# A change to a kernel

A Trainium2 kernel in raw Bass. Each change is traced through the code before it is run; then its result is given, and at the end why.

## The inputs

From the reference program:

~~~python
kernel_name = 'mk_gnn_preln_d4_gnn_r16_819a9d'
~~~

The reference program's inputs, by name, type and shape:

~~~text
x: float32 [6250, 96]
src: int32 [100000]
dst: int32 [100000]
edge_attr_32: float32 [100000, 32]
edge_type_8: int32 [100000]
L0_gnn_We: float32 [32, 96]
L0_gnn_be: float32 [96]
L0_gnn_W1: float32 [96, 96]
L0_gnn_b1: float32 [96]
L0_gnn_W2: float32 [96, 96]
L0_gnn_b2: float32 [96]
L0_gnn_gamma: float32 [96]
L0_gnn_beta: float32 [96]
L1_gnn_t_emb: float32 [1, 384]
L1_gnn_W1: float32 [96, 96]
L1_gnn_b1: float32 [96]
L1_gnn_W2: float32 [96, 96]
L1_gnn_b2: float32 [96]
L1_gnn_We: float32 [384, 96]
L1_gnn_be: float32 [96]
L2_gnn_weights: float32 [2, 8, 8, 12, 12]
L2_gnn_loop_w: float32 [2, 96, 96]
L2_gnn_bias: float32 [2, 96]
~~~

## The kernel

This version passes the check below. Parts that the changes do not touch are left out, as marked.

~~~python
import concourse.bass as bass
from concourse import mybir
from contextlib import ExitStack
F32, I32 = mybir.dt.float32, mybir.dt.int32
F16, F8, U8 = mybir.dt.float16, mybir.dt.float8e4, mybir.dt.uint8
ALU, ACT = mybir.AluOpType, mybir.ActivationFunctionType
X = mybir.AxisListType.X
P = 128
N, D, E = 6250, 96, 100000
NB = -(-N // P)
LAST = N - (NB - 1) * P
W = NB * D
ED = 32
RELS, BASES = 8, 8
SUB = D // BASES
T_DIM = 384
STEPS = 10
# ... lines 18 to 21 left out
ECP = EC + 1
CH = 71
NCH = EC // CH
assert NCH * CH == EC and NCH % 2 == 1
GT = 8
SLOTS = 4
# ... lines 28 to 33 stand in the diff
BANK = 512
CB = BANK // D
# ... lines 36 to 42 left out
SB = 7
SG = NB // SB
assert SG * SB == NB and SG == 7
GC = SB * P
PG = 2
HALF = GC // 2
PC = PG * GC
RING = 4
MOST = 16
ZS = 64.0
class Count:
    def __init__(self, sem):
        self.sem, self.value, self.kept = sem, 0, []
# ... lines 56 to 58 left out
    def enter(self, i, per):
        self.kept.append((self.value, per))
        self.value = self.value + i * per
        self.at = self.value
    def leave(self, trips):
        before, per = self.kept.pop()
        self.value = before + per * trips
def build(nc, x, src, dst, edge_attr_32, edge_type_8, L0_gnn_We, L0_gnn_be, L0_gnn_W1, L0_gnn_b1,
# ... lines 67 to 69 left out
    with ctx:
        ctx.enter_context(nc.allow_non_contiguous_dma("small weights, transposed on the way"))
        def sb(name, shape, dt=F32):
            return ctx.enter_context(nc.sbuf_tensor(name, shape, dt))
        def sem(name):
            return ctx.enter_context(nc.semaphore(name))
# ... lines 76 to 81 left out
        counts = nc.dram_tensor("edge_counts", (SG, P, NB * GC), U8).ap()
# ... lines 83 to 86 left out
        acc = sb("edge_sums", [P, W])
        tab = sb("own_term", [P, W])
        hT_whole = sb("h_transposed", [P, NB * P])
        hT = hT_whole[0:D, :]
        tile_rows = sb("table_rows_of_tiles", [P, 2 * T], I32)
        row_src, row_rel = tile_rows[:, 0:T], tile_rows[:, T:2 * T]
# ... lines 93 to 100 stand in the diff
        drow = sb("edge_target_row", [P, ECP], I32)
        sloc = sb("edge_source_place", [P, ECP])
        def work(k, dt=F32):
            whole, k = (tab, k) if k < 6 else (hT_whole, k)
            lo = k * ECP if k < 6 else 2 * CH * ED + (k - 6) * ECP
# ... lines 106 to 113 left out
        rows = sb("rows", [P, SLOTS, GT * D])
        flat = rows[:, :, :].rearrange("p s w -> p (s w)")
        low, high = flat[:, 0:ECP].bitcast(I32), flat[:, ECP:2 * ECP].bitcast(I32)
        onehot = sb("onehot", [P, 2, GT * P])
# ... lines 118 to 124 left out
        def bytes_of(a, lo, n, dt):
            size = 2 if dt == F16 else 1 if dt == F8 else 4
# ... lines 127 to 142 stand in the diff
        z = tab[:, :].bitcast(F16).rearrange("p (b f) -> p b f", f=2 * D)
# ... lines 144 to 146 left out
        ones = sb("ones", [P, P])
        before = sb("before", [P, P])
# ... lines 149 to 178 left out
        deg = {"dst": sb("deg_dst", [P, NB]), "src": sb("deg_src", [P, NB])}
# ... lines 180 to 188 left out
        hist_room = onehot[:, :, :].rearrange("p s w -> p (s w)").bitcast(mybir.dt.bfloat16)
        oh_loc = hist_room[:, 0:2 * HC * P].rearrange("p (s c n) -> p s c n", s=2, c=HC)
# ... lines 191 to 197 stand in the diff
        f1 = sb("L3_factor", [P, NB])
        f2 = sb("L3_last_factor", [P, NB])
# ... lines 200 to 205 stand in the diff
        weights_in = sem("weights_in")
# ... lines 207 to 226 left out
        hist_ready = sem("hist_ready")
# ... lines 228 to 241 stand in the diff
        counts_in = [sem(f"counts_in{i}") for i in range(SG)]
# ... lines 243 to 251 left out
        rec_arrived = [sem(f"rec_arrived{i}") for i in range(SLOTS)]
        rec_free = sem("rec_free")
# ... lines 254 to 260 stand in the diff
        eaw_ready = sem("eaw_ready")
# ... lines 262 to 268 stand in the diff
        std_out = sem("std_out")
# ... lines 270 to 297 left out
        def blocks(a, q=None, n=CB):
            v = a[:, :].rearrange("p (b f) -> p b f", f=D)
            return v if q is None else v[:, q * n:min(NB, (q + 1) * n), :]
        def by_node(s, lo=0, hi=NB):
# ... lines 302 to 311 stand in the diff
        @block.sync
        def _(sp):
# ... lines 314 to 317 left out
            sp.dma_start(blocks(xs)[:, 0:NB - 1, :], x[0:(NB - 1) * P, :].rearrange("(b p) f -> p b f", p=P)).then_inc(x_in, 16)
            sp.dma_start(blocks(xs)[0:LAST, NB - 1, :], x[(NB - 1) * P:N, :]).then_inc(x_in, 16)
# ... lines 320 to 325 left out
            for l in range(2):
                for b in range(BASES):
                    to = rw[l][b * SUB:(b + 1) * SUB, :].rearrange("i (r c) -> i r c", r=RELS)[:, :, b * SUB:(b + 1) * SUB]
# ... lines 329 to 354 left out
            for i in range(2):
                sp.wait_ge(scattered[i], 16 * CH * ((NCH + 1 - i) // 2))
            sp.wait_ge(last_scattered, 16)
            with sp.Fori(0, ROUNDS) as it:
                for g in range(SLOTS):
                    sp.wait_ge(rec_free, it * SLOTS + g + 1)
                    sp.dma_start(rec_in[:, g, :, :].rearrange("p t w -> p (t w)"),
                                 rec_dst_rows[:, bass.ds((it * SLOTS + g) * (GT * RW), GT * RW)]).then_inc(rec_arrived[g], 16)
# ... lines 363 to 369 stand in the diff
                sp.wait_ge(table_ready, 2 + k)
# ... lines 371 to 409 left out
        def _(pool):
            made = 0
# ... lines 412 to 433 left out
            at = bass.IndirectOffsetOnAxis
# ... lines 435 to 448 left out
            def gather(g, source, index, width=D):
                for j in range(GT):
                    pool.indirect_dma_start(out=rows[:, g, j * D:(j + 1) * D], out_offset=None, in_=source,
                                            in_offset=at(ap=index(g, j), axis=0)).then_inc(gathered[g], 16)
            pool.wait_ge(table_out, 16)
# ... lines 454 to 460 stand in the diff
                           allow_small_or_imprecise_dtypes=True).then_inc(col_no_made, 1)
            def gather_all(source, first):
                with pool.Fori(0, ROUNDS) as it:
                    for g in range(SLOTS):
                        pool.wait_ge(idx_in[g], (first - ROUNDS + it + 1) * 16)
# ... lines 466 to 495 left out
        def _(act):
# ... lines 497 to 528 left out
            with act.Fori(0, ROUNDS) as it:
                for g in range(SLOTS):
                    G = it * SLOTS + g
                    act.wait_ge(rec_arrived[g], 16 * (it + 1))
                    t0 = G * GT
# ... lines 534 to 566 left out
            nc.scalar.activation(t_sig[:, :], t_row[:, :], ACT.Sigmoid).then_inc(t_act, 1)
# ... lines 568 to 610 stand in the diff
            for l, site in enumerate(("L2a", "L2b")):
                keep_transposed(3 + l)
                for b in range(NB):
                    act.wait_ge(rel_ps[l], b + 1)
                    if b >= 2:
# ... lines 616 to 622 stand in the diff
            with act.If(over_most == 0):
                act.sem_inc(bank_free, SB)
                with act.Fori(0, STEPS) as k:
                    with act.Fori(0, SG) as g:
                        n = k * SG + g
                        act.wait_ge(sums_used, n + 1)
                        for j in range(SB):
                            act.wait_ge(bank_done, n * SB + SB + j + 1)
                            nc.scalar.copy(sums[:, j, :], banks[j][:, 0:2 * D]).then_inc(bank_free, 1)
            with act.Else():
                def put_src(slot, at_col, waits):
# ... lines 634 to 637 left out
                    nc.scalar.copy(stage_pos[:, slot, :], pos_src[:, bass.ds(at_col, CH)]).then_inc(s_staged, 1)
# ... lines 639 to 641 left out
                with act.Fori(0, (NCH - 3) // 2) as i:
                    for slot in range(2):
                        put_src(slot, (2 * i + 2 + slot) * CH, (i + 1) * (16 * CH))
                put_src(0, (NCH - 1) * CH, 16 * CH * ((NCH - 1) // 2))
# ... lines 646 to 654 stand in the diff
                nc.tensor.matmul(pbank[0][:, 0:NB], ones[:, :], cnt[:, :], start=True, stop=True)
                nc.tensor.matmul(pbank[1][:, 0:NB], before[:, :], cnt[:, :], start=True, stop=True)
                nc.tensor.matmul(tbank[0][0:NB, 0:1], cnt[:, :], ones[:, 0:1], start=True, stop=True).then_inc(tot_ready, 1)
# ... lines 658 to 660 left out
                for half in range(2):
                    last = nc.tensor.matmul(part[half][0:1, 0:T // 2], ones[0:NB, 0:1],
                                            tile_ge[:, half * (T // 2):(half + 1) * (T // 2)], start=True, stop=True)
                last.then_inc(off_ready, 1)
            for k in range(2):
                hist = pbank[k][:, 0:NB]
                def count(slot, number, columns, start=False, stop=False):
                    pe.wait_ge(hist_ready, number)
                    for c in range(columns):
                        last = nc.tensor.matmul(hist, oh_loc[:, slot, c, :], oh_blk[:, slot, c, :],
                                                start=start and c == 0, stop=stop)
                    last.then_inc(hist_used, 1)
                count(0, (HS + 1) * k + 1, HC, start=True)
                with pe.Fori(0, HS // 2) as i:
# ... lines 675 to 690 stand in the diff
                    pe.wait_ge(ea_packed, G + 1)
                    for half in range(2):
                        pe.wait_ge(eaT_sb, 2 * G + half + 1)
                        nc.tensor.transpose(tbank[0][:, 0:P], ea_flat[:, half * P:(half + 1) * P],
                                            ident[:, :]).then_inc(eaT_ps, 1)
                        pe.wait_ge(eaT_sb, 2 * G + half + 2)
                        pe.wait_ge(pre_ready, G + 1)
# ... lines 698 to 704 stand in the diff
                    if q >= 2:
                        pe.wait_ge(hT_sb[n], q - 1)
                    for b in range(4 * q, min(NB, 4 * q + 4)):
                        last = nc.tensor.transpose(tbank[q % 2][0:D, (b - 4 * q) * P:(b - 4 * q + 1) * P],
                                                   a[:, b * D:(b + 1) * D], ident[:, :])
                    last.then_inc(hT_ps[n], 1)
# ... lines 711 to 720 left out
            for q in range(NQ):
# ... lines 722 to 724 left out
                for b in range(CB * q, min(NB, CB * q + CB)):
                    last = nc.tensor.transpose(pbank[q % 2][:, (b - CB * q) * D:(b - CB * q + 1) * D],
# ... lines 727 to 729 left out
            for c in range(3):
                last = nc.tensor.matmul(pbank[0][:, 0:D], t_rep[:, c, :], we1[:, c, :], start=(c == 0), stop=(c == 2))
            last.then_inc(t_ps, 1)
            def project(n, w_, tn):
                for q in range(NQ):
# ... lines 735 to 737 left out
                    for b in range(CB * q, min(NB, CB * q + CB)):
# ... lines 739 to 779 stand in the diff
                pe.wait_ge(proj_used[2 + l], NQ)
                for b in range(NB):
# ... lines 782 to 785 left out
                    for half in range(2):
                        last = nc.tensor.matmul(pair[half][:, 0:4 * D], hT[:, b * P:(b + 1) * P],
                                                rw[l][:, half * 4 * D:(half + 1) * 4 * D], start=True, stop=True)
# ... lines 789 to 797 stand in the diff
                pe.sem_inc(slot_free, SG - 1)
                pe.sem_inc(bank_done, SB)
                with pe.Fori(0, STEPS) as k:
                    with pe.Fori(0, SG) as g:
                        n = k * SG + g
                        for c in range(SG):
                            pe.wait_ge(z_ready, k * SG + c + 1)
                            pe.wait_ge(counts_in[c], (n + 1) * 16)
                            for j in range(SB):
# ... lines 807 to 810 left out
                                for i in range(SB):
                                    last = nc.tensor.matmul(banks[j][:, 0:2 * D],
# ... lines 813 to 815 left out
                                if c == SG - 1:
                                    last.then_inc(bank_done, 1)
                            if c < SG - 1:
# ... lines 819 to 825 stand in the diff
            def then(ins):
                chain.step(ins)
                dve.wait_ge(chain.sem, chain.value)
# ... lines 829 to 842 stand in the diff
                    V.bn_stats(stats[:, b, :], xs[:, b * D:(b + 1) * D]).then_inc(dve_step, 1)
                chain.value = chain.value + NB
                dve.wait_ge(dve_step, chain.value)
# ... lines 846 to 848 left out
                dve.wait_ge(dve_step, chain.value)
                V.tensor_scalar(rstd[:, :], mv[:, :, 1], 1e-5, None, ALU.add).then_inc(std_in, 1)
# ... lines 851 to 862 left out
            for key, loc, row in (("src", sloc, srow), ("dst", dloc, drow)):
                then(V.memset(blk[key][:, EC:ECP], 2.0 * NB))
                then(V.memset(loc[:, EC:ECP], 0.0))
                for lo, hi, n in ((0, EC, P), (EC, ECP, ER)):
# ... lines 867 to 871 left out
                    then(V.scalar_tensor_tensor(row[0:n, lo:hi], low[0:n, lo:hi], float(NB), high[0:n, lo:hi],
                                                ALU.mult, ALU.add))
            for lo, hi, n in ((0, EC, P), (EC, ECP, ER)):
# ... lines 875 to 881 stand in the diff
                dve.sem_inc(cnt_ready, 1)
                dve.wait_ge(tot_ready, k + 1)
                then(V.tensor_scalar(totT_i[:, :], tbank[0][0:NB, 0:1], float(P - 1), None, ALU.add))
                then(V.tensor_scalar(totT_i[:, :], totT_i[:, :], 7, None, ALU.logical_shift_right))
                then(V.tensor_scalar(totT[:, :], totT_i[:, :], 1.0, None, ALU.max))
                dve.sem_inc(tilesT_ready, 1)
                then(V.tensor_scalar(tot_i[:, :], pbank[0][:, 0:NB], float(P - 1), None, ALU.add))
                then(V.tensor_scalar(tot_i[:, :], tot_i[:, :], 7, None, ALU.logical_shift_right))
                then(V.tensor_scalar(tot[:, :], tot_i[:, :], 1.0, None, ALU.max))
                then(V.tensor_tensor_scan(ends[:, :], tot[:, :], acc[:, 0:NB], 0.0, ALU.add, ALU.add))
                then(V.tensor_tensor(start[:, :], ends[:, :], tot[:, :], ALU.subtract))
                then(V.scalar_tensor_tensor(start[:, :], start[:, :], float(P), pbank[1][:, 0:NB], ALU.mult, ALU.add))
                then(V.tensor_scalar(start[:, :], start[:, :], -1.0, None, ALU.add))
                dve.wait_ge(endT_ready, k + 1)
                then(V.tensor_copy(endT[:, :], tbank[1][0:NB, 0:1]))
# ... lines 897 to 905 stand in the diff
                    then(V.copy_predicated(pos_f, eq, cum))
                then(V.tensor_copy(low, pos_f))
                then(V.tensor_scalar(high, low, 7, None, ALU.logical_shift_right))
                then(V.tensor_scalar(low, low, P - 1, None, ALU.bitwise_and))
# ... lines 910 to 917 stand in the diff
                        dve.wait_ge(hist_used, used)
# ... lines 919 to 936 left out
            then(V.tensor_copy(deg["dst"][:, :], pbank[0][:, 0:NB]))
            then(V.tensor_copy(deg["src"][:, :], pbank[1][:, 0:NB]))
# ... lines 939 to 972 stand in the diff
                    n = t0 + j + f * T
                    dve.wait_ge(oh_free, n + 1)
                    V.tensor_scalar(cols_oh[j % RING][:, 0:width], col_no[:, 0:width], src_col[:, bass.ds(t0 + j, 1)], None,
# ... lines 976 to 992 stand in the diff
            V.tensor_tensor(h[:, :], h[:, :], acc[:, :], ALU.add).then_inc(hT_in[0], 1)
# ... lines 994 to 998 left out
            dve.wait_ge(dve_step, chain.value)
# ... lines 1000 to 1006 left out
            for q in range(NQ):
# ... lines 1008 to 1010 left out
                V.tensor_tensor(a, a, pbank[q % 2][:, 0:n * D].rearrange("p (b f) -> p b f", f=D), ALU.add).then_inc(back_used, 1)
            dve.wait_ge(back_used, NQ)
# ... lines 1013 to 1027 stand in the diff
            then(V.tensor_copy(w_col, norm2[:, :]))
            then(V.reciprocal(norm2[:, :], norm2[:, :]))
            dve.wait_ge(t_ps, 1)
            then(V.tensor_tensor(t_row[:, :], pbank[0][:, 0:D], be1_row[:, :], ALU.add))
            dve.sem_inc(t_pre, 1)
# ... lines 1033 to 1040 left out
            def projected(n, scale, row):
                for q in range(NQ):
# ... lines 1043 to 1045 left out
                    if scale is not None:
                        V.tensor_tensor(blocks(tab, q), p, by_node(scale, CB * q, CB * q + m), ALU.mult).then_inc(proj_used[n], 1)
                    else:
                        V.tensor_tensor(blocks(tab, q), p, by_feature(row, m), ALU.add).then_inc(proj_used[n], 1)
                dve.wait_ge(proj_used[n], NQ)
# ... lines 1051 to 1058 stand in the diff
                then(V.tensor_tensor(blocks(to), blocks(acc), by_feature(row[:, :], NB), ALU.add))
                dve.sem_inc(silu_in if n else hT_in[2], 1)
# ... lines 1061 to 1065 left out
            for l, site in enumerate(("L2a", "L2b")):
                dve.sem_inc(hT_in[3 + l], 1)
                projected(2 + l, None, bias2[:, l, :])
                for b in range(NB):
                    dve.wait_ge(rel_ps[l], b + 1)
                    if b >= 2:
# ... lines 1072 to 1079 stand in the diff
                    then(V.tensor_scalar(h[:, :], acc[:, :], 0.0, None, ALU.max))
# ... lines 1081 to 1091 stand in the diff
                chain = Count(dense_step)
# ... lines 1093 to 1129 left out
                dve.wait_ge(z_ready, (STEPS + 1) * SG)
                then(V.tensor_tensor(blocks(acc), blocks(acc), by_node(f2), ALU.mult))
                V.tensor_tensor(xs[:, :], xs[:, :], acc[:, :], ALU.add).then_inc(y_ready, 1)
            with dve.Else():
                chain = Count(general_step)
                then(V.tensor_tensor(blocks(tab), blocks(h), by_node(w_col), ALU.mult))
                then(V.tensor_scalar(h[:, :], h[:, :], ALPHA, None, ALU.mult))
                then(V.tensor_scalar(w_row, w_row, BETA, None, ALU.mult))
# ... lines 1138 to 1147 stand in the diff
                    dve.sem_inc(table_ready, 1)
                    chain.leave(STEPS)
                then(V.tensor_scalar(acc[:, :], acc[:, :], 1.0 / THETA, None, ALU.mult))
                V.tensor_tensor(xs[:, :], xs[:, :], acc[:, :], ALU.add).then_inc(y_ready, 1)
# ... lines 1152 to 1169 left out
~~~

## The check

Each version is built for the chip and then run in the instruction-level simulator with its race detector on. The run must end, and the outputs must be finite and agree with the reference within bounds. A version can fail by a data race, a semaphore race, a deadlock, NaN or inf, wrong values, a read of memory that it has not written, or a refusal by the build. The simulator fills memory that was never written with NaN and refuses most reads of bytes that still belong to an earlier tile. The race detector takes semaphore waits and drains, with what follows from them, as order. Queue order serves between TensorE's matmuls and transposes, except in the row-tile case below; on another engine it does not order a compute instruction's write after an earlier compute instruction's read, whatever the distance. It also counts as data races, when nothing orders them, two engines on one PSUM bank and 32-partition quadrant, reads included; two matmuls from different row tiles of one tiling mode into one bank and quadrant; and two Pool instructions in which different Q7 cores both read or both write the same 16 partitions, the cores being counted from each operand's start partition. A wait on an engine's compute instruction covers its earlier compute instructions. Most reads of SBUF or PSUM bytes last written under another tensor's name are refused, padding included.

## Change 1, to the kernel above

~~~diff
--- before.py
+++ after.py
@@ -28,6 +28,7 @@
 T = 832
 assert T >= E // P + NB and T % (GT * SLOTS) == 0
 ROUNDS = T // (GT * SLOTS)
+PADT = GT
 GROUPS = T // GT
 RW = 36
 SW = 2
@@ -93,8 +94,8 @@
         src_col = sb("source_column", [P, T])
         by_src = tile_rows[:, :].rearrange("p (t w) -> p t w", w=SW)
         loc_dst = sb("place_of_target", [P, T])
-        off_dst = sb("block_offset_dst", [1, T], I32)
-        off_src = sb("block_offset_src", [1, T], I32)
+        tiles_dst = sb("block_of_tile_dst", [1, T + 2 * PADT], I32)
+        tiles_src = sb("block_of_tile_src", [1, T + 2 * PADT], I32)
         pos_dst = sb("record_row_dst", [P, ECP], I32)
         pos_src = sb("record_row_src", [P, ECP], I32)
         srow, rrow, dloc = tile_rows[:, 0:ECP], tile_rows[:, ECP:2 * ECP], loc_dst[:, 0:ECP]
@@ -127,16 +128,15 @@
             return a[:, lo // 4:(lo + n * size) // 4].bitcast(dt) if dt != F32 else a[:, lo // 4:lo // 4 + n]
         cols_oh = [bytes_of(hT_whole, i * PC * 2, PC, F16) for i in range(RING)]
         rows_oh = [bytes_of(hT_whole, RING * PC * 2 + i * P * 2, P, F16) for i in range(RING)]
-        over_out = bytes_of(hT_whole, RING * (PC + P) * 2, PC, F16)
-        counted = bytes_of(hT_whole, RING * (PC + P) * 2 + PC * 2, PC, F8)
-        assert RING * (PC + P) * 2 + PC * 3 <= NB * P * 4
+        whole_counts = bytes_of(hT_whole, RING * (PC + P) * 2, PC, F16)
+        over_out = bytes_of(hT_whole, RING * (PC + P) * 2 + PC * 2, PC, F16)
+        counted = bytes_of(hT_whole, RING * (PC + P) * 2 + PC * 4, PC, F8)
+        assert RING * (PC + P) * 2 + PC * 5 <= NB * P * 4
         stage_f = stage[:, :, :, :].rearrange("p s c w -> p (s c w)").bitcast(F32)
         rel_bytes = 2 * RELS * D * 4
         col_no = bytes_of(stage_f, rel_bytes, PC, F16)
-        flags = stage_f[0:1, (rel_bytes + PC * 2) // 4:(rel_bytes + PC * 2) // 4 + 3 * T].bitcast(I32)
-        is_first, is_last, blk_of = flags[:, 0:T], flags[:, T:2 * T], flags[:, 2 * T:3 * T]
-        assert rel_bytes + PC * 2 + 3 * T * 4 <= 2 * CH * RW * 4
-        over = sb("over_16", [P, NB * 16])
+        assert rel_bytes + PC * 2 <= 2 * CH * RW * 4
+        over = sb("over_16", [P, NB * 4])
         slot_bytes = SB * GC
         slots = [bytes_of(hT_whole, i * slot_bytes, slot_bytes, F8) for i in range(4)] \
             + [bytes_of(stage_f, i * slot_bytes, slot_bytes, F8) for i in range(3)]
@@ -191,7 +191,6 @@
         oh_blk = hist_room[:, 2 * HC * P:2 * HC * (P + NB)].rearrange("p (s c b) -> p s c b", s=2, c=HC)
         blk_no = flat[:, 2 * ECP + T:2 * ECP + T + HC * NB]
         place_no = sb("place_no", [P, P], F16)
-        zero_oh = sb("zero_oh", [P, P], F16)
         minus = sb("minus_16", [P, 1])
         most = sb("most", [P, 1])
         flag = sb("flag", [1, 1], I32)
@@ -200,6 +199,7 @@
         banks = [ctx.enter_context(nc.psum_tensor(f"bank{i}", [P, BANK], F32)) for i in range(8)]
         wide = banks[0:4]
         tbank, pbank, part = banks[0:2], banks[2:4], banks[4:8]
+        summed = banks[7][:, 0:D]
         consts = sem("consts")
         edges_in = sem("edges_in")
         x_in = sem("x_in")
@@ -228,14 +228,16 @@
         hist_used = sem("hist_used")
         hist_out = sem("hist_out")
         idx_in = [sem(f"idx_in{i}") for i in range(SLOTS)]
-        flags_ready = sem("flags_ready")
         col_no_made = sem("col_no_made")
+        kept = sem("kept")
+        packed = sem("packed")
+        checked = sem("checked")
+        tiles_known = sem("tiles_known")
         oh_ready = sem("count_onehot_ready")
         oh_free = sem("count_onehot_free")
         act_begun = sem("act_begun")
-        counted_ready = sem("counted_ready")
+        dve_begun = sem("dve_begun")
         counts_out = [sem(f"counts_out{i}") for i in range(4)]
-        evac_done = sem("evac_done")
         most_ready = sem("most_ready")
         most_ps = sem("most_ps")
         flag_ready = sem("flag_ready")
@@ -254,7 +256,6 @@
         gathered = [sem(f"gathered{i}") for i in range(SLOTS)]
         onehot_ready = sem("onehot_ready")
         rows_free = sem("rows_free")
-        part_free = sem("part_free")
         ea_packed = sem("ea_packed")
         eaT_ps = sem("eaT_ps")
         eaT_sb = sem("eaT_sb")
@@ -262,7 +263,6 @@
         pre_ready = sem("pre_ready")
         msg_ready = sem("msg_ready")
         pool_begun = sem("pool_begun")
-        sums_begun = sem("sums_begun")
         table_ready = sem("table_ready")
         table_out = sem("table_out")
         std_in = sem("std_in")
@@ -302,10 +302,12 @@
             return s[:, lo:hi].unsqueeze(2).broadcast_to([P, hi - lo, D])
         def by_feature(r, n):
             return r.unsqueeze(1).broadcast_to([P, n, D])
-        def load_row(eng, a, at, most):
-            return nc.values_load_multi_w_load_instructions(
-                a[0:1, bass.ds(at, GT)], engines=(eng.engine,), min_val=0, max_val=most,
-                skip_runtime_bounds_check_because="they are flags, or clamped to the last block's when made")[1]
+        def blocks_of(eng, tiles, t0):
+            def load(at, n, most):
+                return nc.values_load_multi_w_load_instructions(
+                    tiles[0:1, bass.ds(t0 + at, n)], engines=(eng.engine,), min_val=0, max_val=most,
+                    skip_runtime_bounds_check_because="the blocks are clamped to the last one when they are made")[1]
+            return load(PADT - 1, 1, NB) + load(PADT, GT, NB - 1), load(PADT + GT, 1, NB)
         FIRST = {"L0": 0, "L1a": ROUNDS, "L1b": 2 * ROUNDS, "L2a": 3 * ROUNDS, "L2b": 4 * ROUNDS}
         L3_FIRST = 5 * ROUNDS
         block = ctx.enter_context(nc.Block())
@@ -363,7 +365,7 @@
             def stage_rows(first, source):
                 with sp.Fori(0, ROUNDS) as it:
                     for g in range(SLOTS):
-                        sp.wait_ge(rows_free, (first + it) * SLOTS + g + 1)
+                        sp.wait_ge(rows_free, ((first + it) * SLOTS + g + 1) * GT)
                         sp.dma_start(idx_st[:, g, :], source(it * (SLOTS * GT) + g * GT)).then_inc(idx_in[g], 16)
             sp.wait_ge(msg_ready, GROUPS)
             for k, site in enumerate(("L1a", "L1b")):
@@ -454,7 +456,7 @@
             with pool.Fori(0, ROUNDS) as it:
                 for g in range(SLOTS):
                     pool.wait_ge(rec_arrived[g], 16 * (it + 1))
-                    pool.wait_ge(rows_free, it * SLOTS + g + 1)
+                    pool.wait_ge(rows_free, (it * SLOTS + g + 1) * GT)
                     begin()
                     gather(g, table, lambda g, j: rec_in[:, g, j, 0:1])
             nc.gpsimd.iota(col_no, pattern=[[1, PC]], base=0, channel_multiplier=0,
@@ -568,43 +570,65 @@
             act.wait_ge(root_in, 1)
             nc.scalar.sqrt(factors[:, :, :], factors[:, :, :]).then_inc(root_out, 1)
             std(2)
-            act.sem_inc(evac_done, 1)
             for f in range(4):
                 act.sem_inc(counts_out[f], 16)
-            def keep_counts(f):
+            act.sem_inc(checked, 1)
+            def keep_sums(first, tiles):
+                with act.Fori(0, ROUNDS) as it:
+                    for g in range(SLOTS):
+                        of, after = blocks_of(act, tiles, it * (SLOTS * GT) + g * GT)
+                        of = of + after
+                        for j in range(GT):
+                            n = (first + it) * (SLOTS * GT) + g * GT + j
+                            with act.If(of[j + 1] != of[j + 2]):
+                                act.wait_ge(rows_free, n + SLOTS * GT + 1)
+                                act.sem_inc(act_begun, 1)
+                                nc.scalar.copy(acc[:, bass.ds(of[j + 1] * D, D)], summed).then_inc(kept, 1)
+                                act.wait_ge(kept, n + 2)
+                                act.sem_inc(act_begun, 1)
+                            with act.Else():
+                                act.sem_inc(kept, 1)
+            def keep_counts(first, f):
                 groups = min(PG, SG - f * PG)
                 with act.Fori(0, ROUNDS) as it:
                     for g in range(SLOTS):
                         t0 = it * (SLOTS * GT) + g * GT
-                        last = load_row(act, is_last, t0, 1)
-                        of = load_row(act, blk_of, t0, NB - 1)
+                        of, after = blocks_of(act, tiles_dst, t0)
+                        of = of + after
                         for j in range(GT):
-                            t, n = t0 + j, t0 + j + f * T
-                            with act.If(last[j] != 0):
+                            t, n, b = t0 + j, t0 + j + f * T, of[j + 1]
+                            with act.If(b != of[j + 2]):
                                 act.wait_ge(oh_free, n + RING + 1)
+                                act.wait_ge(checked, n + 1)
+                                act.sem_inc(act_begun, 1)
+                                nc.scalar.copy(acc[:, bass.ds(b * D, D)], summed)
+                                for i in range(2 * groups):
+                                    last = nc.scalar.copy(whole_counts[:, i * HALF:(i + 1) * HALF], wide[i][:, 0:HALF])
+                                last.then_inc(kept, 1)
+                                act.wait_ge(kept, (first + it) * (SLOTS * GT) + g * GT + j + 2)
                                 act.wait_ge(counts_out[f], (t + 1) * 16)
                                 act.sem_inc(act_begun, 1)
-                                for i in range(2 * groups):
-                                    nc.scalar.copy(counted[:, i * HALF:(i + 1) * HALF], wide[i][:, 0:HALF], saturate=False)
-                                    last_in = nc.scalar.activation(
-                                        over_out[:, i * HALF:(i + 1) * HALF], wide[i][:, 0:HALF], ACT.Relu,
-                                        bias=minus[:, 0:1], accum_out=over[:, bass.ds(of[j] * 16 + 4 * f + i, 1)])
-                                last_in.then_inc(counted_ready, 1)
-                                act.wait_ge(counted_ready, n + 1)
-                                to = counts[f * PG:f * PG + groups, :, bass.ds(of[j] * GC, GC)]
+                                nc.scalar.copy(counted[:, 0:groups * GC], whole_counts[:, 0:groups * GC],
+                                               saturate=False).then_inc(packed, 1)
+                                act.wait_ge(packed, n + 1)
+                                to = counts[f * PG:f * PG + groups, :, bass.ds(b * GC, GC)]
                                 act.dma_start(to.rearrange("g p c -> p g c"),
                                               counted[:, 0:groups * GC].bitcast(U8).rearrange("p (g c) -> p g c", g=groups)
                                               ).then_inc(counts_out[f], 16)
+                                nc.scalar.activation(over_out[:, 0:groups * GC], whole_counts[:, 0:groups * GC],
+                                                     ACT.Relu, bias=minus[:, 0:1],
+                                                     accum_out=over[:, bass.ds(b * 4 + f, 1)]).then_inc(checked, 1)
                             with act.Else():
-                                act.sem_inc(counted_ready, 1)
+                                act.sem_inc(kept, 1)
+                                act.sem_inc(packed, 1)
                                 act.sem_inc(counts_out[f], 16)
-                            act.sem_inc(evac_done, 1)
+                                act.sem_inc(checked, 1)
                 act.wait_ge(counts_out[f], 16 * (T + 1))
-            act.wait_ge(flags_ready, 1)
+                act.wait_ge(checked, (f + 1) * T + 1)
             keep_transposed(1)
-            keep_counts(0)
+            keep_counts(FIRST["L1a"], 0)
             keep_transposed(2)
-            keep_counts(1)
+            keep_counts(FIRST["L1b"], 1)
             act.wait_ge(silu_in, 1)
             nc.scalar.activation(acc[:, :], tab[:, :], ACT.Sigmoid).then_inc(silu_out, 1)
             std(3)
@@ -616,7 +640,7 @@
                         act.wait_ge(rel_out[l][b % 2], 16 * (b // 2))
                     lo = (tbank if b % 2 else pbank)[0]
                     nc.scalar.copy(rel_st[:, b % 2, 0:4 * D], lo[:, 0:4 * D]).then_inc(rel_a[l], 1)
-                keep_counts(2 + l)
+                keep_counts(FIRST[site], 2 + l)
             std(4)
             act.wait_ge(flag_ready, 1)
             over_most = act.value_load(flag[0:1, 0:1], min_val=0, max_val=1)
@@ -646,9 +670,11 @@
                 act.wait_ge(s_scattered[1], 16 * CH * ((NCH - 1) // 2))
                 nc.scalar.copy(stage[0:ER, 1, 0, 0:1], drow[0:ER, EC:ECP])
                 nc.scalar.copy(stage[0:ER, 1, 0, 1:2].bitcast(F32), sloc[0:ER, EC:ECP]).then_inc(last_staged, 1)
+                with act.Fori(0, STEPS) as k:
+                    keep_sums(L3_FIRST + k * ROUNDS, tiles_src)
         @block.tensor
         def _(pe):
-            pe.sem_inc(rows_free, SLOTS)
+            pe.sem_inc(rows_free, SLOTS * GT)
             pe.wait_ge(consts, CONSTS)
             for k in range(2):
                 pe.wait_ge(cnt_ready, k + 1)
@@ -675,16 +701,30 @@
                     for s in range(2):
                         count(1 - s, (HS + 1) * k + 2 + 2 * i + s, HC)
                 count(1, (HS + 1) * (k + 1), 1, stop=True)
-            def scatter_add(g, G):
+            def sum_tiles(g, G, tiles, t0, f=None):
+                of, _ = blocks_of(pe, tiles, t0)
+                halves = 0 if f is None else 2 * min(PG, SG - f * PG)
                 pe.wait_ge(onehot_ready, G + 1)
-                pe.wait_ge(part_free, G + 1)
+                def products(j, first):
+                    nc.tensor.matmul(summed, onehot[:, g % 2, j * P:(j + 1) * P], rows[:, g, j * D:(j + 1) * D],
+                                     start=first, stop=True, skip_group_check=True).then_inc(rows_free, 1)
+                    for i in range(halves):
+                        last = nc.tensor.matmul(wide[i][:, 0:HALF], rows_oh[j % RING],
+                                                cols_oh[j % RING][:, i * HALF:(i + 1) * HALF], start=first,
+                                                stop=True, skip_group_check=True)
+                    if halves:
+                        last.then_inc(oh_free, 1)
                 for j in range(GT):
-                    to = part[2 * (g % 2) + j // 4][:, (j % 4) * D:(j % 4 + 1) * D]
-                    last = nc.tensor.matmul(to, onehot[:, g % 2, j * P:(j + 1) * P],
-                                            rows[:, g, j * D:(j + 1) * D], start=True, stop=True)
-                last.then_inc(rows_free, 1)
+                    if halves:
+                        pe.wait_ge(oh_ready, t0 + j + f * T + 1)
+                    with pe.If(of[j + 1] != of[j]):
+                        pe.wait_ge(kept, G * GT + j + 1)
+                        products(j, True)
+                    with pe.Else():
+                        products(j, False)
             pe.wait_ge(weights_in, 16 * WEIGHTS)
             pe.wait_ge(hist_out, 1)
+            pe.wait_ge(tiles_known, 1)
             with pe.Fori(0, ROUNDS) as it:
                 for g in range(SLOTS):
                     G = it * SLOTS + g
@@ -698,7 +738,7 @@
                         last = nc.tensor.matmul(pbank[half][:, 0:4 * D], eaT[:, :], we_diag[:, :], start=True, stop=True)
                     last.then_inc(eaw_ready, 1)
                     pe.wait_ge(msg_ready, G + 1)
-                    scatter_add(g, G)
+                    sum_tiles(g, G, tiles_dst, G * GT)
             def transpose_nodes(n, a):
                 pe.wait_ge(hT_in[n], 1)
                 for q in range(NT):
@@ -739,41 +779,21 @@
                         last = nc.tensor.matmul(pbank[q % 2][:, (b - CB * q) * D:(b - CB * q + 1) * D],
                                                 hT[:, b * P:(b + 1) * P], w_[:, :], start=True, stop=True)
                     last.then_inc(proj_ps[n], 1)
-            def count_tiles(f, t0):
-                first = load_row(pe, is_first, t0, 1)
-                halves = 2 * min(PG, SG - f * PG)
-                for j in range(GT):
-                    n = t0 + j + f * T
-                    with pe.If(first[j] != 0):
-                        pe.wait_ge(evac_done, n + 1)
-                        for i in range(halves):
-                            nc.tensor.matmul(wide[i][:, 0:HALF], zero_oh[:, :], col_no[:, 0:HALF], start=True,
-                                             stop=True, skip_group_check=True)
-                    pe.wait_ge(oh_ready, n + 1)
-                    for i in range(halves):
-                        last = nc.tensor.matmul(wide[i][:, 0:HALF], rows_oh[j % RING],
-                                                cols_oh[j % RING][:, i * HALF:(i + 1) * HALF], start=False,
-                                                stop=True, skip_group_check=True)
-                    last.then_inc(oh_free, 1)
-            def sum_edges(first, f=None):
+            def sum_edges(first, tiles, f=None):
                 with pe.Fori(0, ROUNDS) as it:
                     for g in range(SLOTS):
                         pe.wait_ge(gathered[g], (first + it + 1) * (16 * GT))
-                        scatter_add(g, (first + it) * SLOTS + g)
-                        if f is not None:
-                            count_tiles(f, it * (SLOTS * GT) + g * GT)
-                if f is not None:
-                    pe.wait_ge(evac_done, (f + 1) * T + 1)
+                        sum_tiles(g, (first + it) * SLOTS + g, tiles, it * (SLOTS * GT) + g * GT, f)
+                pe.wait_ge(kept, (first + ROUNDS) * (SLOTS * GT) + 1)
             transpose_nodes(1, h)
             pe.wait_ge(t_pre, 1)
             project(0, w1b, 1)
-            pe.wait_ge(flags_ready, 1)
             pe.wait_ge(proj_used[0], NQ)
-            sum_edges(FIRST["L1a"], 0)
+            sum_edges(FIRST["L1a"], tiles_dst, 0)
             transpose_nodes(2, acc)
             project(1, w2b, 2)
             pe.wait_ge(proj_used[1], NQ)
-            sum_edges(FIRST["L1b"], 1)
+            sum_edges(FIRST["L1b"], tiles_dst, 1)
             for l, site in enumerate(("L2a", "L2b")):
                 transpose_nodes(3 + l, h)
                 project(2 + l, lw[l], 3 + l)
@@ -789,9 +809,9 @@
                     last.then_inc(rel_ps[l], 1)
                 pe.wait_ge(rel_a[l], NB)
                 pe.wait_ge(rel_b[l], NB)
-                sum_edges(FIRST[site], 2 + l)
+                sum_edges(FIRST[site], tiles_dst, 2 + l)
             pe.wait_ge(most_ready, 1)
-            nc.tensor.matmul(banks[7][0:1, 0:1], most[:, :], ones[:, 0:1], start=True, stop=True).then_inc(most_ps, 1)
+            nc.tensor.matmul(banks[6][0:1, 0:1], most[:, :], ones[:, 0:1], start=True, stop=True).then_inc(most_ps, 1)
             pe.wait_ge(flag_ready, 1)
             over_most = pe.value_load(flag[0:1, 0:1], min_val=0, max_val=1)
             with pe.If(over_most == 0):
@@ -819,7 +839,7 @@
                                 last.then_inc(slot_free, 1)
             with pe.Else():
                 with pe.Fori(0, STEPS) as k:
-                    sum_edges(L3_FIRST + k * ROUNDS)
+                    sum_edges(L3_FIRST + k * ROUNDS, tiles_src)
         @block.vector
         def _(dve):
             chain = Count(dve_step)
@@ -829,14 +849,13 @@
             V = nc.vector
             V.memset(xs[:, (NB - 1) * D:W], 0.0)
             V.memset(we_diag[:, :], 0.0)
-            V.memset(zero_oh[:, :], 0.0)
             V.memset(minus[:, :], -float(MOST))
             V.memset(over[:, :], 0.0)
             V.memset(rw[0][:, :], 0.0)
             V.memset(rw[1][:, :], 0.0)
             V.memset(stage[:, :, :, :].bitcast(F32).rearrange("p s c w -> p (s c w)"), 0.0)
             V.memset(acc[:, :], 0.0).then_inc(memset_done, 1)
-            dve.sem_inc(part_free, 2)
+            dve.sem_inc(kept, 1)
             dve.sem_inc(pre_ready, 1)
             def norm(number, relu_to):
                 for b in range(NB):
@@ -875,7 +894,7 @@
                 then(V.scalar_tensor_tensor(rrow[0:n, lo:hi], srow[0:n, lo:hi], float(RELS),
                                             ints["type"][0:n, lo:hi], ALU.mult, ALU.add))
             dve.wait_ge(consts, CONSTS)
-            def sort(k, key, pos, off):
+            def sort(k, key, pos, tiles):
                 for b in range(NB):
                     then(V.tensor_scalar(cum, blk[key], float(b), 0.0, ALU.is_equal, ALU.add,
                                          accum_out=cnt[:, b:b + 1]))
@@ -897,9 +916,11 @@
                 then(V.tensor_scalar(tile_ge[:, :], tile_no[:, :], endT[:, 0:1], None, ALU.is_ge))
                 dve.sem_inc(ge_ready, 1)
                 dve.wait_ge(off_ready, k + 1)
+                then(V.memset(tiles[:, :].bitcast(F32), 0.0))
+                then(V.tensor_scalar(tiles[:, :], tiles[:, :], float(NB), None, ALU.add))
                 for half in range(2):
-                    then(V.tensor_scalar(off[0:1, half * (T // 2):(half + 1) * (T // 2)], part[half][0:1, 0:T // 2],
-                                         float(NB - 1), float(D), ALU.min, ALU.mult))
+                    lo = PADT + half * (T // 2)
+                    then(V.tensor_scalar(tiles[0:1, lo:lo + T // 2], part[half][0:1, 0:T // 2], float(NB - 1), None, ALU.min))
                 for b in range(NB):
                     then(V.tensor_scalar(eq, blk[key], float(b), None, ALU.is_equal))
                     then(V.tensor_tensor_scan(cum, eq, zero_row, start[:, b:b + 1], ALU.add, ALU.add))
@@ -910,8 +931,9 @@
                 V.scalar_tensor_tensor(pos[:, :], low, float(T), high, ALU.mult, ALU.add).then_inc(pos_ready, 1)
                 dve.wait_ge(pos_ready, k + 1)
             then(V.memset(pos_f, 0.0))
-            sort(0, "dst", pos_dst, off_dst)
-            sort(1, "src", pos_src, off_src)
+            sort(0, "dst", pos_dst, tiles_dst)
+            sort(1, "src", pos_src, tiles_src)
+            dve.sem_inc(tiles_known, 1)
             def hist(k, key, loc):
                 def make(slot, c0, n, used):
                     if used is not None:
@@ -939,34 +961,35 @@
             dve.sem_inc(hist_out, 1)
             V.tensor_tensor(blocks(tab), blocks(h), by_feature(be_row[:, :], NB), ALU.add).then_inc(table_ready, 1)
             def make_onehot(g, G, places_of):
-                dve.wait_ge(rows_free, G + SLOTS - 1)
+                dve.wait_ge(rows_free, (G + SLOTS - 1) * GT)
                 V.tensor_tensor(onehot[:, g % 2, :].rearrange("p (t n) -> p t n", t=GT),
                                 places[:, :].rearrange("p (t n) -> p t n", t=GT),
                                 places_of.unsqueeze(2).broadcast_to([P, GT, P]), ALU.is_equal).then_inc(onehot_ready, 1)
-            def add_products(g, G, t0, off):
-                to = load_row(dve, off, t0, (NB - 1) * D)
-                dve.wait_ge(rows_free, G + SLOTS + 1)
-                for j in range(GT):
-                    a = acc[:, bass.ds(to[j], D)]
-                    p = part[2 * (g % 2) + j // 4][:, (j % 4) * D:(j % 4 + 1) * D]
-                    then(V.tensor_tensor(a, a, p, ALU.add))
-                dve.sem_inc(part_free, 1)
             with dve.Fori(0, ROUNDS) as it:
-                chain.enter(it, SLOTS * GT)
                 for g in range(SLOTS):
                     G = it * SLOTS + g
                     dve.wait_ge(rec_arrived[g], 16 * (it + 1))
                     make_onehot(g, G, rec_in[:, g, :, 2].bitcast(F32))
+                    of, after = blocks_of(dve, tiles_dst, G * GT)
+                    of = of + after
                     dve.wait_ge(gathered[g], (it + 1) * (16 * GT))
                     dve.wait_ge(eaw_ready, G + 1)
                     for half in range(2):
                         a = rows[:, g, half * 4 * D:(half + 1) * 4 * D]
                         last = V.tensor_tensor(a, a, pbank[half][:, 0:4 * D], ALU.add)
                     last.then_inc(pre_ready, 1)
-                    add_products(g, G, it * (SLOTS * GT) + g * GT, off_dst)
+                    for j in range(GT):
+                        n = G * GT + j
+                        with dve.If(of[j + 1] != of[j + 2]):
+                            dve.wait_ge(rows_free, n + SLOTS * GT + 1)
+                            V.tensor_copy(acc[:, bass.ds(of[j + 1] * D, D)], summed).then_inc(kept, 1)
+                            dve.wait_ge(kept, n + 2)
+                            dve.sem_inc(dve_begun, 1)
+                        with dve.Else():
+                            dve.sem_inc(kept, 1)
                     dve.wait_ge(msg_ready, G + 1)
                     dve.sem_inc(rec_free, 1)
-                chain.leave(ROUNDS)
+            dve.wait_ge(kept, T + 1)
             def count_onehots(f, t0):
                 width = min(PG, SG - f * PG) * GC
                 for j in range(GT):
@@ -976,17 +999,14 @@
                                     ALU.is_equal)
                     V.tensor_scalar(rows_oh[j % RING], place_no[:, :], loc_dst[:, bass.ds(t0 + j, 1)], None,
                                     ALU.is_equal).then_inc(oh_ready, 1)
-            def sum_edges(first, off, places_of, f=None):
+            def sum_edges(first, places_of, f=None):
                 with dve.Fori(0, ROUNDS) as it:
-                    chain.enter(it, SLOTS * GT)
                     for g in range(SLOTS):
-                        G = (first + it) * SLOTS + g
                         t0 = it * (SLOTS * GT) + g * GT
-                        make_onehot(g, G, places_of(t0))
+                        make_onehot(g, (first + it) * SLOTS + g, places_of(t0))
                         if f is not None:
                             count_onehots(f, t0)
-                        add_products(g, G, t0, off)
-                    chain.leave(ROUNDS)
+                dve.wait_ge(kept, (first + ROUNDS) * (SLOTS * GT) + 1)
                 if f is not None:
                     dve.wait_ge(oh_free, (f + 1) * T + RING)
                     then(V.tensor_scalar(src_col[:, :], src_col[:, :], -float(PC), None, ALU.add))
@@ -1013,15 +1033,8 @@
             then(V.tensor_scalar(src_col[:, :], src_col[:, :], -1.0, -float(P * NB - 1), ALU.add, ALU.mult))
             then(V.scalar_tensor_tensor(src_col[:, :], row_src, float(P), src_col[:, :], ALU.mult, ALU.add))
             then(V.tensor_copy(place_no[:, :], places[:, 0:P]))
-            then(V.memset(flags.bitcast(F32), 0.0))
-            then(V.tensor_tensor(is_first[:, 1:T], off_dst[:, 1:T], off_dst[:, 0:T - 1], ALU.not_equal))
-            then(V.tensor_tensor(is_last[:, 0:T - 1], off_dst[:, 1:T], off_dst[:, 0:T - 1], ALU.not_equal))
-            then(V.tensor_scalar(is_first[:, 0:1], is_first[:, 0:1], 1.0, None, ALU.add))
-            then(V.tensor_scalar(is_last[:, T - 1:T], is_last[:, T - 1:T], 1.0, None, ALU.add))
-            then(V.tensor_scalar(blk_of, off_dst[:, :], 1.0 / D, None, ALU.mult))
             dve.wait_ge(col_no_made, 1)
             dve.sem_inc(oh_free, RING)
-            dve.sem_inc(flags_ready, 1)
             then(V.tensor_scalar(dinv, deg["dst"][:, :], 1.0, None, ALU.add))
             then(V.tensor_scalar(norm2[:, :], deg["dst"][:, :], 1.0, None, ALU.max))
             then(V.tensor_scalar(w_row, deg["src"][:, :], 1.0, None, ALU.max))
@@ -1051,8 +1064,7 @@
             for n, row in ((0, b1_row), (1, b2_row)):
                 projected(n, dinv, None)
                 dve.sem_inc(table_ready, 1)
-                then(V.memset(acc[:, :], 0.0))
-                sum_edges(FIRST["L1a" if n == 0 else "L1b"], off_dst, lambda t: loc_dst[:, bass.ds(t, GT)], n)
+                sum_edges(FIRST["L1a" if n == 0 else "L1b"], lambda t: loc_dst[:, bass.ds(t, GT)], n)
                 to = tab if n else acc
                 then(V.tensor_tensor(acc[:, :], acc[:, :], tab[:, :], ALU.add))
                 then(V.tensor_tensor(blocks(acc), blocks(acc), by_node(dinv), ALU.mult))
@@ -1072,8 +1084,7 @@
                         dve.wait_ge(rel_out[l][b % 2], 16 * (b // 2))
                     hi = (tbank if b % 2 else pbank)[1]
                     V.tensor_copy(rel_st[:, b % 2, 4 * D:8 * D], hi[:, 0:4 * D]).then_inc(rel_b[l], 1)
-                then(V.memset(acc[:, :], 0.0))
-                sum_edges(FIRST[site], off_dst, lambda t: loc_dst[:, bass.ds(t, GT)], 2 + l)
+                sum_edges(FIRST[site], lambda t: loc_dst[:, bass.ds(t, GT)], 2 + l)
                 then(V.tensor_tensor(blocks(acc), blocks(acc), by_node(norm2), ALU.mult))
                 then(V.tensor_tensor(acc[:, :], acc[:, :], tab[:, :], ALU.add))
                 if l == 0:
@@ -1081,11 +1092,12 @@
                 else:
                     then(V.tensor_tensor(xs[:, :], xs[:, :], acc[:, :], ALU.add))
             norm(4, h)
-            dve.wait_ge(evac_done, 4 * T + 1)
+            dve.wait_ge(checked, 4 * T + 1)
             then(V.tensor_reduce(most[:, :], over[:, :], X, ALU.max))
+            then(V.tensor_scalar(most[:, :], most[:, :], 1.0, None, ALU.min))
             dve.sem_inc(most_ready, 1)
             dve.wait_ge(most_ps, 1)
-            then(V.tensor_scalar(flag[:, :], banks[7][0:1, 0:1], 0.0, None, ALU.is_gt))
+            then(V.tensor_scalar(flag[:, :], banks[6][0:1, 0:1], 0.0, None, ALU.is_gt))
             dve.sem_inc(flag_ready, 1)
             over_most = dve.value_load(flag[0:1, 0:1], min_val=0, max_val=1)
             with dve.If(over_most == 0):
@@ -1138,10 +1150,8 @@
                 dve.sem_inc(table_ready, 1)
                 dve.wait_ge(by_src_in, 16)
                 with dve.Fori(0, STEPS) as k:
-                    chain.enter(k, T + 4)
-                    then(V.memset(acc[:, :], 0.0))
-                    dve.sem_inc(sums_begun, 1)
-                    sum_edges(L3_FIRST + k * ROUNDS, off_src, lambda t: by_src[:, bass.ds(t, GT), 1].bitcast(F32))
+                    chain.enter(k, 3)
+                    sum_edges(L3_FIRST + k * ROUNDS, lambda t: by_src[:, bass.ds(t, GT), 1].bitcast(F32))
                     then(V.tensor_tensor(blocks(acc), blocks(acc), by_node(w_row), ALU.mult))
                     then(V.tensor_tensor(acc[:, :], acc[:, :], h[:, :], ALU.add))
                     then(V.tensor_tensor(blocks(tab), blocks(acc), by_node(w_col), ALU.mult))
~~~

### Trace

1. The hunks in order.
- `PADT = GT` (8).
- `off_dst/off_src` become `tiles_dst/tiles_src`, [1, 848] I32.
- In `hT_whole`, `whole_counts` is new and `over_out` and `counted` shift. `flags` leaves `stage_f`, and `over` shrinks to NB*4.
- `zero_oh` goes. `summed = banks[7][:, 0:D]`.
- Semaphores `kept, packed, checked, tiles_known, dve_begun` come in. `flags_ready, counted_ready, evac_done, part_free, sums_begun` go out.
- `load_row` becomes `blocks_of`.
- `rows_free` counts tiles instead of groups (sp, pool, pe, dve).
- Act: `keep_sums` is new and `keep_counts` is rewritten.
- PE: `sum_tiles` accumulates a block in PSUM. `most` moves to bank 6.
- DVE: `sort` fills `tiles`. L0 copies sums out. `add_products`, the `acc` memsets and the chain entries go.

2. Layout. PC = 2*7*128 = 1792. The rings take 4*(1792+128)*2 = 15360 bytes. `whole_counts` ends at 18944, `over_out` at 22528 and `counted` at 24320, against 25088. The ranges are disjoint. Net SBUF falls: tiles +128 bytes, over -2352, zero_oh -256. HALF = 448 fp32 = 1792 bytes, which fits one bank.

3. Who writes `tiles` before its reads? The memset of the F32 view gives 0, the add gives 49 everywhere, and then `tiles[0:1, lo:lo + T // 2]` with lo = 8 and 424 fills 8..839 with min(count, 48). Each step is under `then`. `tiles_known` follows both sorts, and PE waits on it before L0. Act has lost `flags_ready`, but `keep_transposed(1)` needs transposes that PE issues after its wait on `tiles_known`, so act's loads are ordered. DVE waited on its own writes.

4. Indices. For t0 = 0, `blocks_of` gives tiles[7] = 49, tiles[8..15] and tiles[16]. `of[j]`, `of[j+1]`, `of[j+2]` are the previous, present and next tile. Tile 0 compares 0 with 49, so it starts a group. At t0 = 824 the after value is tiles[840] = 49, unlike 48, so tile 831 closes one. `tot` is at least 1 per block and the sum is at most 781+49 = 830, below 832, so all 49 blocks occur and each is copied once. `acc` therefore needs no zeroing: 48*96+96 = 4704 = W. The scan's zeros `acc[:, 0:NB]` still come from the initial memset, before L0.

5. `rows_free`, initially 32. Pool at G waits (G+1)*8. Group G-4 finished gives 32+(G-3)*8 = (G+1)*8, which agrees. `make_onehot` waits (G+3)*8, meaning group G-2 is finished, as two onehot slots need. At G = 0 and 1 it needs 24 and 32, both present. `stage_rows` at first = 26 needs 105*8 = 840 = 32+808, meaning groups through 100 are done and slot 0 is free.

6. `kept` in L0. It starts at 1. Tile n adds 1, either by the copy after `rows_free >= n+33` or by the Else `sem_inc`. PE at a first tile waits n+1. Could Else increments run ahead and release PE before the previous block is read? Tile n-1 is then a closing tile: its increment comes from the copy itself, and DVE waits n+2 in its own numbering before going on. So the threshold includes that read. At n = 0 the initial 1 suffices; after tile 831 the value is 833 = T+1, which DVE waits for before adding `acc` to h.

7. L0 deadlock and early release. DVE adds to rows, signals `pre_ready`, then handles the eight tiles. PE reaches `sum_tiles` after `msg_ready`, which needs only `pre_ready`. A closing tile waits for its product, and the next first product waits for the copy, so there is no cycle. A group without a closing tile no longer makes DVE wait for matmuls before `rec_free`. Is `rec_in` then freed too soon? The gather has been awaited, and `msg_ready` follows act's work and also `pre_ready`, which follows DVE's onehot read. The matmuls read `rows` and `onehot`, guarded in step 5. The printed lines leave no open reader; act's middle (lines 534 to 566) is left out.

8. PSUM in L1 and L2. `products` writes bank 7 and then banks 0 to 3, with `start` on the block's first tile. The Trainium skill's PSUM page says `first_mm` clears the bits of a whole bank in the written quadrants. Each of these banks holds a single group, so nothing else is cleared. The full output range is overwritten, so dropping the zero matmul loses nothing. In L0 the transposes and `eaw` products use banks 0, 2 and 3, not 7.

9. Act's reads of these banks. `oh_free >= n+RING+1` is the last wide matmul of tile n, and PE completes in order, so `summed` is covered too. Act copies bank 7 and the wide banks and puts `kept` on the last copy. PE's next tile is a first one and waits for that. At f = 3, groups = 1, so two halves are written and two are read. At the end of each sum PE waits `kept` (first+26)*32+1 before it transposes into banks 0 and 1. No collision remains there.

10. SBUF reuse on act. `whole_counts` is written after `checked >= n+1`. `checked` starts at 1 and gets one per tile, so every earlier Relu must have ended, even when an Else increment overtakes it. `counted` is written after `counts_out[f] >= (t+1)*16`, which needs all earlier DMAs. The copy to F8 follows the `kept` wait and the DMA follows `packed`. Before the next `keep_transposed` act waits both `counts_out` at 16*(T+1) and `checked` at (f+1)*T+1, so hT cannot overwrite a live buffer. Act's first write of `whole_counts` into hT's bytes follows PE's `oh_free`, hence after its projections.

11. `acc` now has act as writer. Act's first copy follows PE's product, which follows DVE's `oh_ready` or `onehot_ready`, hence all DVE reads before the sum. `transpose_nodes(2, acc)` precedes on PE too. DVE reads again only after `kept` at the phase end. Ordered both ways.

12. Progress in L1 and L2. DVE's ring needs `oh_free`; PE needs `oh_ready` and, at a first tile, `kept`; act needs `oh_free`, its own DMA and its own Relu. For tile n these point backwards only. The increments of `kept` pass from DVE to act only after DVE's wait at T+1, through hT.

13. `over`: column b*4+f peaks at 195 of 196. Relu sums from F16 give a positive value exactly when a count passes 16. `most` is reduced, capped at 1, summed into bank 6 and compared. Counts to 16 are exact in both formats. DVE waits `checked` 4*T+1 = 3329.

14. Operands. GpSimd touches no PSUM. Act's `summed` read is fp32, and `accum_out` is [P,1]. The new If compares two registers rather than a register with 0. Registers per group fall on act from 16 to 10, while DVE and PE go from 8 to 10. The builder's register limit is not printed.

15. Removed chain counts: L0 and `sum_edges` have no `then` left inside their loops. The general branch keeps three per step, matching `chain.enter(k, 3)`. `keep_sums` waits `rows_free` n+33 and starts a new step's copy only after PE's first product, so DVE's reads of `acc` precede it.

16. Weighing: no fault was found. The riskiest new access is PE's restart of bank 7 while a reader still copies it; `pe.wait_ge(kept, G * GT + j + 1)` with the keeper's `kept` n+2 wait closes it. The remaining doubt is the builder's register use and lines left out. The forecast is a pass.

Verdict before the run: it passes the check (chance of passing: 82 in 100).

### Result

The version passed the check.

## Why change 1 passed

A near version failed with a semaphore race:

~~~text
SemaphoreRace: DVE (I-19970) increments semaphore 135:kept from 115 to 116 and is not ordered after PE (I-12648)'s wait for it >= 115, which can be met by DVE (I-19947) (incremented it to 115) and also by this update: on hardware the wait may pass after either.
~~~

From that version to this one:

~~~diff
--- before.py
+++ after.py
@@ -192,5 +192,4 @@
         blk_no = flat[:, 2 * ECP + T:2 * ECP + T + HC * NB]
         place_no = sb("place_no", [P, P], F16)
-        zero_oh = sb("zero_oh", [P, P], F16)
         minus = sb("minus_16", [P, 1])
         most = sb("most", [P, 1])
@@ -238,4 +237,5 @@
         oh_free = sem("count_onehot_free")
         act_begun = sem("act_begun")
+        dve_begun = sem("dve_begun")
         counts_out = [sem(f"counts_out{i}") for i in range(4)]
         most_ready = sem("most_ready")
@@ -264,5 +264,4 @@
         msg_ready = sem("msg_ready")
         pool_begun = sem("pool_begun")
-        sums_begun = sem("sums_begun")
         table_ready = sem("table_ready")
         table_out = sem("table_out")
@@ -586,4 +585,6 @@
                                 act.sem_inc(act_begun, 1)
                                 nc.scalar.copy(acc[:, bass.ds(of[j + 1] * D, D)], summed).then_inc(kept, 1)
+                                act.wait_ge(kept, n + 2)
+                                act.sem_inc(act_begun, 1)
                             with act.Else():
                                 act.sem_inc(kept, 1)
@@ -849,5 +850,4 @@
             V.memset(xs[:, (NB - 1) * D:W], 0.0)
             V.memset(we_diag[:, :], 0.0)
-            V.memset(zero_oh[:, :], 0.0)
             V.memset(minus[:, :], -float(MOST))
             V.memset(over[:, :], 0.0)
@@ -984,4 +984,6 @@
                             dve.wait_ge(rows_free, n + SLOTS * GT + 1)
                             V.tensor_copy(acc[:, bass.ds(of[j + 1] * D, D)], summed).then_inc(kept, 1)
+                            dve.wait_ge(kept, n + 2)
+                            dve.sem_inc(dve_begun, 1)
                         with dve.Else():
                             dve.sem_inc(kept, 1)
~~~

The easiest place to break is PE's restart of bank 7 while the finished block is still being copied out. PE guards it with `pe.wait_ge(kept, G * GT + j + 1)`. That guard works only if no later increment can stand in for the copy's.

`kept` starts at 1 and gains one per tile. In L0 it comes from `V.tensor_copy(acc[:, bass.ds(of[j + 1] * D, D)], summed).then_inc(kept, 1)` when the copy completes, or from a bare `dve.sem_inc(kept, 1)`.

The near version lacks `dve.wait_ge(kept, n + 2)` after the copy. Its message concerns PE's wait for 115, the first tile n = 114. Likely I-19947 is tile 113's copy and I-19970 is tile 114's bare increment; the message names only DVE and the values. With the copy still running, the bare increment could lift 114 to 115 and release PE onto the bank. The rule, that a wait must not be open to a different increment, comes from the message. The PSUM page adds that sequencer instructions do not wait for engine instructions to complete.

In the passing version, tile 113 waits for 113 + 2 = 115 before DVE goes on, so the next increment cannot supply that value. `act.wait_ge(kept, n + 2)` in `keep_sums` does the same for L3. What each added `sem_inc` alone contributes is not run.

On a chip. No chip run of this version is shown, and a pass in the simulator leaves that open.

The trace in hindsight. The forecast was right. Step 6 decided it: it asked "Could Else increments run ahead" and closed that with DVE's wait for n+2. This is the near version's fault. Step 16 named the same access and gave the keeper's wait for n+2, with PE's wait, as what closes it.

Step 3, on act's table loads, and step 12, on the hand-over of `kept` from DVE to act, rest on `keep_transposed`, whose body is left out. Step 7 left act's middle lines open, and step 14 left register use open. The pass settles the build and finds no race in the simulated run. It does not show by itself that the general branch with `keep_sums` ran.

To carry over. When one semaphore counts both copies' completions and bare increments for skipped tiles, and a wait on it could be met by either, check that the issuing engine waits for the copy's own count, or has an explicit drain, before it can issue the next increment.
